# A change to a kernel

A Trainium2 kernel in raw Bass. Each change is traced through the code before it is run; then its result is given, and at the end why.

## The inputs

From the reference program:

~~~python
kernel_name = 'mk_xattn_ffn_d4_seqx_r8_2cd600'
~~~

The reference program's inputs, by name, type and shape:

~~~text
x: float32 [8, 128, 512]
ctx_4096: float32 [8, 128, 512]
mask_1x1xSxS2_ff0: float32 [1, 1, 128, 128]
L0_xattn_Wq: float32 [4096, 512]
L0_xattn_Wk: float32 [1024, 512]
L0_xattn_Wv: float32 [1024, 512]
L0_xattn_Wo: float32 [512, 4096]
L0_xattn_q_norm_w: float32 [128]
L0_xattn_k_norm_w: float32 [128]
L0_ffn_ln_w: float32 [512]
L0_ffn_gate_w: float32 [1792, 512]
L0_ffn_up_w: float32 [1792, 512]
L0_ffn_down_w: float32 [512, 1792]
L1_xattn_Wq: float32 [512, 512]
L1_xattn_Wk: float32 [512, 128]
L1_xattn_Wv: float32 [512, 128]
L1_xattn_Wo: float32 [512, 512]
L1_ffn_base_W: float32 [512, 512]
L1_ffn_router_W: float32 [8, 512]
L1_ffn_lora_A: float32 [8, 512, 16]
L1_ffn_lora_B: float32 [8, 16, 512]
L2_xattn_Wq: float32 [512, 4096]
L2_xattn_Wk: float32 [512, 512]
L2_xattn_Wv: float32 [512, 512]
L2_xattn_Wo: float32 [4096, 512]
L2_ffn_w_gate: float32 [1376, 512]
L2_ffn_w_up: float32 [1376, 512]
L2_ffn_w_down: float32 [512, 1376]
L3_xattn_Wq: float32 [512, 512]
L3_xattn_bq: float32 [512]
L3_xattn_Wk: float32 [512, 512]
L3_xattn_bk: float32 [512]
L3_ffn_W_res: float32 [16, 512]
L3_ffn_W_pre: float32 [4, 512]
L3_ffn_W_post: float32 [4, 512]
L3_ffn_H_res_base: float32 [4, 4]
L3_ffn_H_pre_base: float32 [4]
L3_ffn_H_post_base: float32 [4]
L3_ffn_gate: float32 [1]
L3_ffn_W_branch: float32 [128, 128]
~~~

## The kernel

This version passes the check below. Parts that the changes do not touch are left out, as marked.

~~~python
from contextlib import ExitStack
import numpy as np
import concourse.bass as bass
from concourse import mybir
F32 = mybir.dt.float32
F32R = mybir.dt.float32r
ALU = mybir.AluOpType
ACT = mybir.ActivationFunctionType
AX = mybir.AxisListType
P = 128
NB = 8
TOK = NB * P
D = 512
KC = D // P
HALF = TOK // 2
LN_EPS = 1e-5
RMS3_EPS = 1.1920929e-07
# ... lines 18 to 24 left out
def f32(ap):
    return ap.bitcast(F32)
def mm3(pe, out, stationary, moving, first, last):
    (sh, sl), (mh, ml) = stationary, moving
    pe.matmul(out, sh, mh, start=first, stop=False)
    pe.matmul(out, sh, ml, start=False, stop=False)
    return pe.matmul(out, sl, mh, start=False, stop=last)
class Named:
    pass
class Scope:
    def __init__(self, nc, M, ctx, prefix):
        self.nc, self.M, self.ctx, self.prefix = nc, M, ctx, prefix
        self.primed = False
    def sb(self, name, shape, dtype=F32):
        return self.ctx.enter_context(self.nc.sbuf_tensor(f"{self.prefix}_{name}", shape, dtype))
    def pair(self, name, shape):
        return self.sb(name + "_hi", shape, F32R), self.sb(name + "_lo", shape, F32R)
    def sems(self, names, primed=False, by_sync=None):
        sems = [self.nc.alloc_semaphore(name=f"{self.prefix}_{n}") for n in names.split()]
        self.M.used_semaphores.extend(sems)
        if by_sync is not None:
            by_sync.extend(sems)
        for sem in sems if primed else []:
            self.nc.gpsimd.sem_inc(sem, 1)
            self.primed = True
        return sems
# ... lines 51 to 57 left out
        self.M.joint = ExitStack()
# ... lines 59 to 63 left out
def part(pair, *index):
    return pair[0][index], pair[1][index]
def tile_of(b):
    return slice(b * P, (b + 1) * P)
def tile4(c):
    return slice(4 * c * P, 4 * (c + 1) * P)
def load_stage(nc, M, x):
    with ExitStack() as ctx:
        S = Scope(nc, M, ctx, "load")
# ... lines 73 to 79 left out
        def _(pool):
# ... lines 81 to 84 left out
            pool.affine_select(out=M.ident[:], in_=M.ident[:], compare_op=ALU.not_equal, fill=1.0,
                               base=0, pattern=[[-1, P]], channel_multiplier=1).then_inc(s.made, 1)
# ... lines 87 to 91 left out
def norm_stage(nc, M, name, rms_eps=None, feature_scale=None, load_scale=None, keep_rms=None, xn=None,
               normalize=True, turn=True, prefetch=None, context=None):
    with ExitStack() as ctx:
        S = Scope(nc, M, ctx, name)
        s = Named()
        s.stats, s.aggregated, s.pow_step, s.rstd_ready = S.sems("stats aggregated pow_step rstd_ready")
        s.normed, s.turned, s.hi_made, s.split, s.scale_loaded = S.sems("normed turned hi_made split scale_loaded")
        xn = xn if xn is not None else S.sb("xn", [P, NB, D])
        mv = S.sb("mv", [P, NB, 2])
        shifted = S.sb("shifted", [P, NB])
        rstd = S.sb("rstd", [P, NB])
        sq = S.sb("sq", [P, NB])
        rms = keep_rms if keep_rms is not None else S.sb("rms", [P, NB])
        both = S.sb("both", [P, NB])
        factor = both if rms_eps is not None and keep_rms is None else rstd
        bank = [M.bank[i] for i in range(4)]
# ... lines 108 to 122 left out
            def step(ins):
                ins.then_inc(s.pow_step, 1)
                steps[0] += 1
                pool.wait_ge(s.pow_step, steps[0])
# ... lines 127 to 210 left out
    sems = [nc.alloc_semaphore(name=f"{prefix}_{name}") for name in names.split()]
    n.stats, n.aggregated, n.pow_step, n.factor_ready, n.normed, n.turned, n.hi, n.split = sems
    M.used_semaphores.extend(sems)
    n.steps = 0
    n.base = 0
# ... lines 216 to 219 left out
    later.normed, later.turned, later.hi, later.split = n.normed, n.turned, n.hi, n.split
    later.steps = n.steps
    later.base = n.base + NB
    return later
def seam_stats(dve, M, n, b, added, value):
    dve.wait_ge(added, value)
    dve.bn_stats(M.stats[:, b, :], M.x[:, b, :]).then_inc(n.stats, 1)
    dve.wait_ge(n.stats, n.base + b + 1)
    dve.bn_aggr(M.mv[:, b, :], M.stats[:, b, :]).then_inc(n.aggregated, 1)
def seam_factors(pool, M, n, first, last, rms_eps=None):
    at = slice(first, last)
    def step(ins):
        ins.then_inc(n.pow_step, 1)
        n.steps += 1
        pool.wait_ge(n.pow_step, n.steps)
    variance, rstd, sq = M.mv[:, at, 1], M.factor[:, at], M.sq[:, at]
    pool.wait_ge(n.aggregated, n.base + last)
    step(pool.tensor_scalar(sq, variance, LN_EPS, None, ALU.add))
    if rms_eps is None:
        pool.tensor_tensor(rstd, sq, M.neg_half[:, at], ALU.pow).then_inc(n.factor_ready, last - first)
        return
    step(pool.tensor_tensor(rstd, sq, M.neg_half[:, at], ALU.pow))
    step(pool.tensor_tensor(sq, rstd, rstd, ALU.mult))
    step(pool.tensor_tensor(sq, sq, variance, ALU.mult))
# ... lines 244 to 264 stand in the diff
def seam_turn(pe, M, n, b, xn, bank):
    pe.wait_ge(n.normed, n.base + b + 1)
    for c in range(KC):
        last = pe.transpose(bank[:, tile_of(c)], xn[:, tile_of(c)], M.ident[:])
    last.then_inc(n.turned, 1)
def seam_hi(act, M, n, b, bank):
    act.wait_ge(n.turned, n.base + b + 1)
    act.activation(M.nT[0][:, :, tile_of(b)], bank.rearrange("p (c t) -> p c t", c=KC), ACT.Copy).then_inc(n.hi, 1)
def seam_lo(dve, M, n, b, bank):
    dve.wait_ge(n.hi, n.base + b + 1)
    dve.tensor_tensor(M.nT[1][:, :, tile_of(b)], bank.rearrange("p (c t) -> p c t", c=KC),
                      f32(M.nT[0][:, :, tile_of(b)]), ALU.subtract).then_inc(n.split, 1)
def attn0_stage(nc, M, A, ln_w):
# ... lines 278 to 282 left out
    with ExitStack() as ctx:
        S = Scope(nc, M, ctx, "a0")
# ... lines 285 to 290 left out
        s.kv_loaded, s.q_loaded, s.o_loaded, s.small_loaded = S.sems("kv_loaded q_loaded o_loaded small_loaded")
# ... lines 292 to 306 left out
        M.n1 = n
        s.first_hi, s.first_split, s.first_loaded, s.scale_loaded = S.sems("first_hi first_split first_loaded scale_loaded")
        M.first_split = s.first_split
# ... lines 310 to 324 left out
        probs = S.sb("probs", [P, QUAD, P])
        neg_max = S.sb("neg_max", [P, QUAD])
        sums = S.sb("sums", [P, QUAD])
        inv_sums = S.sb("inv_sums", [P, QUAD])
        pT = S.pair("pT", [P, QUAD * P])
        oT = S.pair("oT", [P, QUAD, P])
        B_Y, B_KV, B_Q, B_QT, B_PT, B_O = M.bank[0:6]
        SCORES = M.psum[:, 6:8, :].rearrange("p b (h k) -> p b h k", h=QUAD)
# ... lines 333 to 340 left out
        s.masked, s.pT_split, s.oT_split, s.y_added = S.sems("masked pT_split oT_split y_added", primed=True)
        s.kv_made, s.q_made, s.y_made = S.sems("kv_made q_made y_made", primed=True)
        block = S.joint_block()
        M.block = block
        M.attn0_made = (s.y_made, primed(GROUPS // 2 - 1, UNITS, UNITS))
        M.attn0_added = (s.y_added, primed(GROUPS // 2 - 1, UNITS, UNITS))
# ... lines 347 to 432 left out
            def step(i, u, first=False):
                score(i, u)
                if units_from(i, u) > 1:
                    project_kv(i, u + 1)
                if not first:
                    project_out(i, u - 1)
                if units_from(i, u) > 2:
                    project_q(i, u + 2, (0, 1))
                if ends(i, u):
                    pe.wait_ge(s.masked, primed(i, UNITS, u))
                    pe.wait_ge(s.v_split, primed(i, UNITS, u + 1))
                    for b, bank in enumerate(EARLY):
                        seam_turn(pe, M, n, b, raw_o[:, b], bank)
                turn_p(i, u)
                if units_from(i, u) > 1:
                    turn_kq(i, u + 1)
                if units_from(i, u) > 2:
                    project_q(i, u + 2, (2,))
                weigh_v(i, u)
                if units_from(i, u) > 2:
                    project_q(i, u + 2, (3,))
# ... lines 454 to 461 left out
        def _(act):
# ... lines 463 to 491 left out
            def step(i, u, first=False):
                act.wait_ge(s.max_ready, nth(i, UNITS, u + 1))
                for h in range(QUAD):
                    act.activation(probs[:, h, :], probs[:, h, :], ACT.Exp, bias=neg_max[:, h:h + 1],
                                   accum_out=sums[:, h:h + 1]).then_inc(s.exped, 1)
                if units_from(i, u) > 1:
                    read_kv(i, u + 1)
                if ends(i, u):
                    for b in range(2):
                        seam_hi(act, M, n, b, EARLY[b])
                act.wait_ge(s.p_turned, nth(i, UNITS, u + 1))
                act.activation(pT[0][:], B_PT[:], ACT.Copy).then_inc(s.pT_hi, 1)
                if ends(i, u):
                    for b in range(2, 4):
                        seam_hi(act, M, n, b, EARLY[b])
                if units_from(i, u) > 1:
                    read_turned(i, u + 1)
                act.wait_ge(s.pv_made, nth(i, UNITS, u + 1))
                act.activation(oT[0][:], B_O.rearrange("p (h t) -> p h t", h=QUAD), ACT.Copy).then_inc(s.oT_hi, 1)
                c = next_chunk(i, u)
                if c is not None:
                    act.wait_ge(s.first_loaded, 16)
                    act.wait_ge(s.scale_loaded, 16)
                    act.activation(M.wide[0][:, 0, tile4(c)], M.raw[:, tile4(c)], ACT.Copy,
                                   scale=ln_w[:, c:c + 1]).then_inc(s.first_hi, 1)
                k, t = u // NB + 1, u % NB
                if units_from(i, u) > NB:
                    if t in Q_STEPS:
                        hi_q(i, k, t - Q_STEPS[0])
                    if t in O_STEPS:
                        hi_o(i, k, t - O_STEPS[0])
                    if t == 0:
                        hi_kv(i, k)
                if units_from(i, u) > 2:
                    read_q(i, u + 2)
# ... lines 527 to 549 left out
            def step(i, u):
                if units_from(i, u) > 1:
                    k_factor(i, u + 1)
                if units_from(i, u) > 2:
                    q_factor(i, u + 2)
# ... lines 555 to 656 left out
def attn1_weights(nc, M, A, S):
    W = Named()
    W.raw_v = S.sb("raw_v", [P, KC, P])
    W.arena = S.sb("raw_qk", [P, 4 * KC * 2 * P])
    raw_qk = W.arena[:].rearrange("p (g c w n) -> p g c w n", g=4, c=KC, w=2)
    W.raw_o = M.raw_o[:].rearrange("p (g n) -> p g n", g=4)
    W.head_mask = S.sb("head_mask", [P, QUAD])
    W.w_q = S.pair("w_q", [P, KC, P])
    W.first = S.sb("w_vk", [P, 4 * KC * P], F32R)
    w_v_hi, w_v_lo, w_k_hi, w_k_lo = (W.first[:, tile4(i)].rearrange("p (c n) -> p c n", c=KC) for i in range(4))
    W.w_v, W.w_k = (w_v_hi, w_v_lo), (w_k_hi, w_k_lo)
    names = "v_loaded mask_loaded qk_loaded o_loaded v_hi w_split wk_hi wk_split first_wq_hi first_wq_split"
    (W.v_loaded, W.mask_loaded, W.qk_loaded, W.o_loaded, W.v_hi, W.w_split, W.wk_hi, W.wk_split, W.first_wq_hi,
     W.first_wq_split) = S.sems(names)
    HD, HEADS = 16, 8
# ... lines 672 to 713 left out
    W.q_columns, W.load, W.hi, W.lo = q_columns, load, (hi_v, hi_k, hi_q), (lo_v, lo_k, lo_q)
    return W
def ffn0_stage(nc, M, A, ln_w, W, n2):
# ... lines 717 to 721 left out
    with ExitStack() as ctx:
        S = Scope(nc, M, ctx, "f0")
# ... lines 724 to 734 left out
        xn = S.sb("xn", [P, 4, D])
        w_d = S.pair("w_d", [P, CH, D])
        hT = S.pair("hT", [P, CH, TOK])
        gated = S.sb("gated", [P, 2, HALF])
        prod = S.sb("prod", [P, 2, HALF])
        s.gu_hi, s.d_hi, s.g_made = S.sems("gu_hi d_hi g_made")
        s.gated, s.h_hi, s.h_split = S.sems("gated h_hi h_split")
        to_prime = []
        s.gu_split, s.d_split, s.multiplied, s.y_added = S.sems("gu_split d_split multiplied y_added", by_sync=to_prime)
        s.u_made, s.y_made = S.sems("u_made y_made", by_sync=to_prime)
        G, U, Y = (M.bank[1], M.bank[0]), M.bank[2:4], M.bank[4:8]
# ... lines 746 to 883 left out
def ffn1_weights(nc, M, A, S, arena, first):
    W = Named()
    MID, E = 128, 8
    W.raw_base = arena[:, 0:KC * D].rearrange("p (c n) -> p c n", c=KC)
    W.raw_b = arena[:, KC * D:KC * D + D]
    W.raw_mid = arena[:, (KC + 1) * D:(KC + 1) * D + KC * (MID + E)].rearrange("p (c n) -> p c n", c=KC)
    W.expert = S.sb("expert", [P, E])
    W.w_mid = first[:, 0:KC * 2 * (MID + E)].rearrange("p (c s n) -> p c s n", c=KC, s=2)
    names = "mid_loaded base_loaded b_loaded expert_loaded mid_hi mid_split"
    W.mid_loaded, W.base_loaded, W.b_loaded, W.expert_loaded, W.mid_hi, W.mid_split = S.sems(names)
# ... lines 894 to 898 left out
    def hi(act):
        act.wait_ge(W.mid_loaded, 16)
        act.activation(W.w_mid[:, :, 0], W.raw_mid, ACT.Copy).then_inc(W.mid_hi, 1)
    def lo(dve):
        dve.wait_ge(W.mid_hi, 1)
        dve.tensor_tensor(W.w_mid[:, :, 1], W.raw_mid, f32(W.w_mid[:, :, 0]), ALU.subtract).then_inc(W.mid_split, 1)
    W.load, W.hi, W.lo = load, hi, lo
    return W
def attn1_stage(nc, M, A, W, n, W3, n3):
# ... lines 908 to 910 left out
    HEADS = P // HD
    SCALE = HD ** -0.5
    with ExitStack() as ctx:
        S = Scope(nc, M, ctx, "a1")
# ... lines 915 to 917 left out
        xn = S.sb("xn", [P, NB, D])
        kM = tuple(t[:].rearrange("p s (i t) -> p (s i) t", t=TOK) for t in M.wide)
        probs = M.raw[:].rearrange("p (i h k) -> p i h k", i=2, h=HEADS)
# ... lines 921 to 927 left out
        pT = S.sb("pT", [P, HEADS, P])
# ... lines 929 to 941 left out
        s.q_split, s.y_made, s.y_added = S.sems("q_split y_made y_added", by_sync=to_prime)
        K_BANK, Q_BANK = M.bank[2], M.bank[3]
        PT, O, Y = M.psum[:, 4:6, :], M.bank[6], M.bank[7]
        TURNED_V = M.psum[:, 6:8, :]
        scores = M.psum[:, 0:2, :].rearrange("p j (h k) -> p j h k", k=P)
# ... lines 947 to 950 left out
        TURNED_X = [M.bank[i] for i in (4, 5, 6, 7, 3, 0, 1, 4)]
        pT_copied = (s.pT_low_copied, s.pT_high_copied)
        block = M.block
        M.attn1_made = (s.y_made, primed(LAST, NB, NB))
# ... lines 955 to 1031 left out
            def step(c, b):
                if steps_on(c, b):
                    score(c, b + 1)
                turn_p(c, b)
                if b and piece_of(c, b):
                    piece, half = piece_of(c, b)
                    project_q(c, piece, (half,))
                if b >= 2:
                    project_out(c, b - 2)
                weigh_v(c, b)
                if b:
                    turn_o(c, b - 1)
# ... lines 1044 to 1116 left out
            def step(c, b):
                t = b % NB
                if b >= 2:
                    hi_oT(c, b - 2)
                act.wait_ge(s.p_turned, nth(c, 2 * NB, 2 * b + 1))
                if b:
                    act.wait_ge(s.o_made, nth(c, NB, b))
                act.activation(pT[:, 0:QUAD], PT[:, 0].rearrange("p (h q) -> p h q", q=P),
                               ACT.Copy).then_inc(s.pT_low_copied, 1)
                if b == 0:
                    hi_k(1)
                if steps_on(c, b):
                    exps(c, b + 1, 0)
                    exps(c, b + 1, 1)
                if t == 2 or t == 6 and c is not LAST:
                    hi_q(c, piece_of(c, b)[0])
                if t == 1:
                    hi_o(c, b // NB)
                if t == 3 and c is not LAST:
                    hi_wq(c, b // NB + 1)
# ... lines 1137 to 1168 left out
            def step(c, b):
                t = b % NB
                if t == 1:
                    pool.wait_ge(s.o_hi, nth(c, 1, b // NB + 1))
                    pool.tensor_tensor(w_o[1][:], raw_o[:, bass.ds(c + b // NB, 1), :].rearrange("p j n -> p (j n)"),
                                       f32(w_o[0][:]), ALU.subtract).then_inc(s.o_split, 1)
                if t == 3 and c is not LAST:
                    j = b // NB + 1
                    for chunk in range(CHUNKS):
                        pool.wait_ge(s.wq_hi, nth(c, CHUNKS, CHUNKS * (j - 1) + chunk + 1))
                        to, of = q_columns(w_q[1], chunk, c + j)
                        pool.tensor_tensor(to, of, f32(q_columns(w_q[0], chunk, 0)[0]), ALU.subtract).then_inc(s.wq_split, 1)
# ... lines 1181 to 1220 left out
            def step(c, b):
                t = b % NB
                if b:
                    normalize_o(c, b - 1)
                if b >= 2:
                    lo_oT(c, b - 2)
                if steps_on(c, b):
                    row_max(c, b + 1, 0)
                    row_max(c, b + 1, 1)
                dve.wait_ge(s.p_turned, nth(c, 2 * NB, 2 * b + 2))
                if b:
                    dve.wait_ge(s.o_made, nth(c, NB, b))
                dve.tensor_copy(pT[:, QUAD:], PT[:, 1].rearrange("p (h q) -> p h q", q=P)).then_inc(s.pT_high_copied, 1)
                if b == 0:
                    lo_k(1)
                if b >= 2:
                    add_y(c, b - 2)
                if t == 2 or t == 6 and c is not LAST:
                    lo_q(c, piece_of(c, b)[0])
# ... lines 1240 to 1265 left out
def ffn1_stage(nc, M, A, W, n):
    E, R = 8, 16
# ... lines 1268 to 1270 left out
        S = Scope(nc, M, ctx, "f1")
        s = Named()
        raw_base, raw_b, expert = W.raw_base, W.raw_b, W.expert
        xn = M.raw_o[:].rearrange("p (b n) -> p b n", b=4)
# ... lines 1275 to 1279 left out
        logits = mid[:, :, MID:MID + E]
# ... lines 1281 to 1294 left out
        s.mid_weighted, s.turned, s.mT_hi, s.mT_split, s.y_made = S.sems("mid_weighted turned mT_hi mT_split y_made")
        [s.y_added] = S.sems("y_added")
        block = M.block
        Y = M.bank[4:8] + M.bank[0:2]
        TURNED_X = {b: M.bank[2 + b % 2] for b in range(4, NB)}
# ... lines 1300 to 1366 left out
            def step(ins):
                ins.then_inc(s.routed, 1)
                steps[0] += 1
                dve.wait_ge(s.routed, steps[0])
# ... lines 1371 to 1411 left out
            def lo(b):
                dve.wait_ge(s.mT_hi, b + 1)
                dve.tensor_tensor(mT[1][:, b % 2, :], M.bank[2 + b % 2][:, 0:P], f32(mT[0][:, b % 2, :]),
                                  ALU.subtract).then_inc(s.mT_split, 1)
# ... lines 1416 to 1422 left out
def attn2_stage(nc, M, A):
# ... lines 1424 to 1428 left out
    N = 2 * NB
# ... lines 1430 to 1432 left out
    with ExitStack() as ctx:
        S = Scope(nc, M, ctx, "a2")
# ... lines 1435 to 1459 left out
        probs = S.sb("probs", [P, QUAD, KEYS])
        neg_max = S.sb("neg_max", [P, QUAD])
        sums = S.sb("sums", [P, QUAD])
        inv_sums = S.sb("inv_sums", [P, QUAD])
        pT = tuple(t[:, 1, 2 * D:].rearrange("p (j n) -> p j n", j=2) for t in M.wide)
# ... lines 1465 to 1471 left out
        s.exped, s.pT_split, s.oT_split, s.y_added = S.sems("exped pT_split oT_split y_added", primed=True)
        s.kvp_split, s.q_made, s.y_made, s.kvp_made = S.sems("kvp_split q_made y_made kvp_made", primed=True)
        PROJ = M.bank[0:2]
        SC, PT, O, Y = M.psum[:, 2:4, :], M.psum[:, 4:6, :], M.bank[6], M.bank[7]
        block = S.block()
        scores = SC.rearrange("p j (h k) -> p (j h) k", k=KEYS)
# ... lines 1478 to 1747 left out
def context_side(nc, M, A, S):
    L3 = Named()
    SCALE = 1.0 / float(np.sqrt(D))
    first, second, third = (slice(9 + KC * i, 9 + KC * (i + 1)) for i in range(3))
    L3.w_slots = slice(9, 9 + 2 * KC)
    L3.w = (M.weights[:, first, :], M.weights[:, second, :])
    L3.combined = M.weights[:, first, :]
    L3.side = (M.weights[:, third, :], M.weights[:, second, :])
    L3.LATE = 1
    spread = M.weights[:, 21, :].rearrange("p (k n) -> p k n", k=KC)
    L3.features = [M.weights[:, slot, :] for slot in (9, 10, 11, 12, 22, 23, 0, 1)]
    L3.early_xn = [M.weights[:, slot, :] for slot in (2, 3, 4, 5)]
    L3.bias = S.sb("bias", [P, 2, KC])
    L3.bias_product = S.sb("bias_product", [P, KC])
    L3.ones = S.sb("ones", [P, P])
    L3.side_bias = S.sb("side_bias", [P, KC])
    L3.key_weights = S.sb("key_weights", [P, KC])
    L3.both_biases = S.sb("both_biases", [P, 1])
    L3.key_bias = (S.sb("key_bias", [P, HALF])[:], M.weights[:, 21, :])
# ... lines 1767 to 1770 left out
     L3.f_loaded) = S.sems(names)
    L3.ctx_loaded = (ctx_loaded, ctx_late_loaded)
# ... lines 1773 to 1778 left out
        L3.w_by_d = (M.weights[:, third, :], buffer)
        L3.cT = (M.weights[:, second, :], buffer)
# ... lines 1781 to 1849 left out
        half, c = n // KC, n % KC
# ... lines 1851 to 1865 left out
        act.activation(L3.key_bias[half], KEY_MADE, ACT.Identity, scale=SCALE,
                       bias=L3.both_biases[:]).then_inc(L3.key_copied, 1)
# ... lines 1868 to 1900 left out
def ffn2_stage(nc, M, A, L3, n6):
# ... lines 1902 to 1906 left out
    X, G, U, SG, O = range(5)
    with ExitStack() as ctx:
        S = Scope(nc, M, ctx, "f2")
        T = Named()
# ... lines 1911 to 1982 left out
        with ExitStack() as first:
# ... lines 1984 to 2101 left out
            def _(act):
                def hi(v):
                    act.wait_ge(s.turned, v + 1)
                    if v >= 2:
                        act.wait_ge(s.made, 2 * (v - 1))
                    act.activation(wT[0][:, v % 2], TURN[v % 2].rearrange("p (c n) -> p c n", c=KC),
                                   ACT.Copy).then_inc(s.w_hi, 1)
# ... lines 2109 to 2146 left out
                for u in range(UNITS):
# ... lines 2148 to 2157 left out
                    if u == C2 + 1:
# ... lines 2159 to 2161 left out
                        act.activation(gm[:, 1:2], gm[:, 1:2], ACT.Identity, scale=65536.0,
                                       bias=T.const[:, 2:3]).then_inc(s.gm_act, 1)
# ... lines 2164 to 2186 left out
            def _(dve):
                steps = [0]
                def step(ins):
                    ins.then_inc(s.param_step, 1)
                    steps[0] += 1
                    dve.wait_ge(s.param_step, steps[0])
# ... lines 2193 to 2197 left out
                def params(n, factor=None):
                    dve.wait_ge(s.top_turned, n + 1)
                    highest, lowest = both[:, n, 0:1], both[:, n, 1:2]
                    inverse, scale, limit = (q[:, n, i:i + 1] for i in range(3))
# ... lines 2202 to 2223 left out
                def lo(v):
                    dve.wait_ge(s.w_hi, v + 1)
                    dve.tensor_tensor(wT[1][:, v % 2], TURN[v % 2].rearrange("p (c n) -> p c n", c=KC),
                                      f32(wT[0][:, v % 2]), ALU.subtract).then_inc(s.w_split, 1)
# ... lines 2228 to 2235 left out
                def gated(c):
# ... lines 2237 to 2261 left out
                mean = mv[:, :, 0].unsqueeze(1).to_broadcast([P, 2, NB])
# ... lines 2263 to 2268 left out
                def normalise(b):
                    dve.tensor_scalar(xn[:, b, :], M.x[:, b, :], mv[:, b, 0:1], rstd[:, b:b + 1],
                                      ALU.subtract, ALU.mult).then_inc(s.normed, 1)
# ... lines 2272 to 2462 left out
def attn3_stage(nc, M, A, L3, n, S, W, n7):
    s = Named()
    late_xn = S.sb("xn", [P, 4, D])
    nT = S.sb("nT", [P, NB, D])
    scores = S.sb("scores", [P, 2, P])
    neg_max = S.sb("neg_max", [P, 2])
    sums = S.sb("sums", [P, 2])
    inv_sums = S.sb("inv_sums", [P, 2])
    probs = S.sb("probs", [P, 2, P])
    pT = S.sb("pT", [P, 2, P])
# ... lines 2473 to 2485 stand in the diff
            if b < 2:
                pe.wait_ge(M.ffn2_added, b + 1)
            else:
                pe.wait_ge(n.hi, n.base + b - 1)
# ... lines 2490 to 2530 stand in the diff
            act.wait_ge(n.turned, n.base + b + 1)
            act.activation(nT[:, b, :], TURNED_X[b % 2], ACT.Copy).then_inc(n.hi, 1)
        def exps(b):
            act.wait_ge(s.max_ready, b + 1)
            if b >= 2:
                act.wait_ge(s.turned, b - 1)
                act.wait_ge(s.inverted, b - 1)
            act.activation(probs[:, b % 2, :], scores[:, b % 2, :], ACT.Exp, bias=neg_max[:, b % 2:b % 2 + 1], scale=-1.0,
                           accum_out=sums[:, b % 2:b % 2 + 1]).then_inc(s.exped, 1)
        def copy_p(b):
# ... lines 2541 to 2550 stand in the diff
        for b in range(NB):
            if b + 2 < NB:
                copy_x(b + 2)
# ... lines 2554 to 2559 stand in the diff
            dve.wait_ge(s.scored, b + 1)
            if b == 0:
# ... lines 2562 to 2568 stand in the diff
            dve.wait_ge(s.exped, b + 1)
            dve.reciprocal(inv_sums[:, b % 2:b % 2 + 1], sums[:, b % 2:b % 2 + 1]).then_inc(s.inverted, 1)
        def add_y(b):
            dve.wait_ge(s.inverted, b + 1)
            dve.wait_ge(s.y_made, b + 1)
            dve.scalar_tensor_tensor(out=M.x[:, b, :], in0=Y[b % 2], scalar=inv_sums[:, b % 2:b % 2 + 1],
                                     in1=M.x[:, b, :], op0=ALU.mult, op1=ALU.add).then_inc(s.y_added, 1)
            seam_stats(dve, M, n7, b, s.y_added, b + 1)
        for b in range(4):
            seam_normalise(dve, M, n, b, xn[b])
        M.add_ffn2(4)
        M.add_ffn2(5)
# ... lines 2581 to 2610 stand in the diff
        sp.dma_start(raw_w[:], A["L3_ffn_W"]).then_inc(W.w_loaded, 16)
        sp.dma_start(W.raw_b[:], A["L3_ffn_W_branch"]).then_inc(W.b_loaded, 16)
# ... lines 2613 to 2627 stand in the diff
    ACT_STREAMS = 2
    SLOTS = 4
# ... lines 2630 to 2638 stand in the diff
        scaled_E = S.sb("scaled_E", [P, NB, NS, NS])
        peak = S.sb("peak", [P, NB, NS])
# ... lines 2641 to 2647 left out
        H = S.sb("H", [P, NB, NS * NS])
        pp = S.sb("pp", [P, NB, 2, NS])
        pp_peak = S.sb("pp_peak", [P, NB, 2])
        parts = S.sb("parts", [P, NB, NS, P])
# ... lines 2652 to 2668 stand in the diff
            half.stepped, half.steps = half_steps[number], 0
            half.number, half.tiles = number, slice(number * NB // 2, (number + 1) * NB // 2)
# ... lines 2671 to 2678 stand in the diff
        def along_cols(small):
            return small[:].unsqueeze(2).to_broadcast([P, NB, NS, NS])
# ... lines 2681 to 2683 left out
        def _(sp):
            for b in range(NB):
                sp.wait_ge(s.mixed, b + 1)
                sp.dma_start(out[b], M.x[:, b, :]).then_inc(s.stored, 16)
# ... lines 2688 to 2709 stand in the diff
                    last = pe.matmul(XT[:, b, :], parts[:, b, n, :], M.ident[:], start=n == 0, stop=n == NS - 1)
            last.then_inc(s.turned, 1)
            pe.wait_ge(V.b_loaded, 16)
            pe.wait_ge(s.xT_copied, 1)
            for b in range(NB):
                last = pe.matmul(YB[:, b, :], xT[:, b, :], raw_b[:], start=True, stop=True)
            last.then_inc(s.y_made, 1)
            pe.wait_ge(s.branch_made, NB)
            for b in range(NB):
                pe.matmul(MIX[b], M.ident[:], branch[:, b].rearrange("p n c -> p (n c)"), start=True, stop=False)
            for u, (b, j) in enumerate(ACT_UNITS):
                pe.wait_ge(s.stream_made, u + 1)
                pe.matmul(MIX[b], M.ident[:], streams[:, u % SLOTS].rearrange("p n c -> p (n c)"),
# ... lines 2723 to 2734 stand in the diff
                for half in HALVES:
                    act.wait_ge(s.less_max, 2 * k + half.number + 1)
                    act.activation(E[:, half.tiles], L[:, half.tiles], ACT.Exp).then_inc(s.exped, 1)
                for half in HALVES:
                    act.wait_ge(s.summed, 2 * k + half.number + 1)
# ... lines 2740 to 2755 stand in the diff
                            last = act.activation(branch[:, b, j, :], YB[:, b, :], ACT.Copy, scale=pp[:, b, 1, j:j + 1])
                        last.then_inc(s.branch_made, 1)
# ... lines 2758 to 2763 left out
            for u, (b, j) in enumerate(ACT_UNITS):
                if u >= SLOTS:
                    act.wait_ge(s.stream_added, u - SLOTS + 1)
                for n in range(NS):
                    last = act.activation(streams[:, u % SLOTS, n, :], xn[:, b, tile_of(j)], ACT.Copy,
                                          scale=H[:, b, NS * n + j:NS * n + j + 1])
                last.then_inc(s.stream_made, 1)
        @block.vector
        def _(dve):
            steps = [0]
            def step(ins):
# ... lines 2775 to 2794 stand in the diff
            dve.tensor_tensor(pp[:], pre_post, pp_peak[:].unsqueeze(3).to_broadcast([P, NB, 2, NS]),
                              ALU.subtract).then_inc(s.pp_less, 1)
            step(dve.tensor_scalar(L[:].rearrange("p b i j -> p b (i j)"), logits[:, :, 0:NS * NS], 10.0, None, ALU.mult))
            dve.wait_ge(s.pp_exped, 1)
            step(dve.tensor_reduce(pp_peak[:], pp[:], AX.X, ALU.add))
            step(dve.reciprocal(pp_peak[:], pp_peak[:]))
            dve.tensor_tensor(pp[:], pp[:], pp_peak[:].unsqueeze(3).to_broadcast([P, NB, 2, NS]),
                              ALU.mult).then_inc(s.pp_ready, 1)
            for k in range(2):
# ... lines 2804 to 2808 left out
                for half in HALVES:
                    if k:
                        dve.wait_ge(s.stepped, half.number + 1)
# ... lines 2812 to 2828 left out
            for n, iterations in enumerate(BLOCKS):
                ends = n == len(BLOCKS) - 1
                dve.wait_ge(s.kernel_made, n + 1)
                for k in range(iterations):
# ... lines 2833 to 2852 left out
                    for half in HALVES:
                        dve.wait_ge(half.stepped, half.steps)
                        half_step(half, dve.reciprocal(by_col[:, half.tiles], col_sum[:, half.tiles]))
                for half in HALVES:
                    dve.wait_ge(half.stepped, half.steps)
# ... lines 2858 to 2862 left out
                step(dve.tensor_tensor(L[:], L[:], along_rows(log_row), ALU.add))
                dve.wait_ge(s.log_col_made, n + 1)
                dve.tensor_tensor(L[:], L[:], along_cols(log_col), ALU.add).then_inc(s.L_updated, 1)
            step(dve.tensor_tensor(scaled_E[:], E[:], along_cols(by_col), ALU.mult))
            H4 = H[:].rearrange("p b (i j) -> p b i j", j=NS)
            step(dve.scalar_tensor_tensor(out=H4, in0=scaled_E[:], scalar=gate[:], in1=along_rows(by_row),
# ... lines 2869 to 2874 stand in the diff
                        if k:
                            dve.wait_ge(s.scaled, NS * (NS - ACT_STREAMS) * b + NS * (k - 1) + n + 1)
                        x = M.x[:, b, tile_of(n)]
                        dve.scalar_tensor_tensor(out=x, in0=xn[:, b, tile_of(j)], scalar=H[:, b, NS * n + j:NS * n + j + 1],
                                                 in1=x, op0=ALU.mult, op1=ALU.add).then_inc(s.scaled, 1)
            def add_streams(b):
                dve.wait_ge(s.scaled, NS * (NS - ACT_STREAMS) * (b + 1))
                dve.wait_ge(s.stream_added, ACT_STREAMS * (b + 1))
                dve.tensor_tensor(M.x[:, b, :], M.x[:, b, :], MIX[b], ALU.add).then_inc(s.mixed, 1)
# ... lines 2884 to 2899 left out
def program(nc, A, out, stages=STAGES):
    with ExitStack() as ctx:
# ... lines 2902 to 2916 left out
        psum = ctx.enter_context(nc.psum_tensor("banks", [P, 8, 512], F32))
# ... lines 2918 to 2941 left out
        with ExitStack() as back:
            L = Scope(nc, M, back, "l3")
            M.weights = L.sb("weights", [P, 2 * C2 + 2, D])
            L3 = context_side(nc, M, A, L)
            n6 = seam_semaphores(nc, M, "n6")
            V = ffn3_weights(nc, M, A, Scope(nc, M, back, "w7"))
            L3.load_next = V.load
            ffn2_stage(nc, M, A, L3, n6)
# ... lines 2950 to 2956 stand in the diff
def column_blocks(w, n):
    k, m = w.shape
    return w.reshape(k // P, P, n, m // n).transpose(2, 1, 0, 3)
def row_blocks(w, n):
    k, m = w.shape
    return w.reshape(n, k // n // P, P, m).transpose(0, 2, 1, 3)
def lay_out(I):
# ... lines 2964 to 2993 left out
    base = np.concatenate([I["L3_ffn_H_res_base"].reshape(-1), I["L3_ffn_H_pre_base"], I["L3_ffn_H_post_base"]])
# ... lines 2995 to 3009 left out
~~~

## The check

Each version is built for the chip and then run in the instruction-level simulator with its race detector on. The run must end, and the outputs must be finite and agree with the reference within bounds. A version can fail by a data race, a semaphore race, a deadlock, NaN or inf, wrong values, a read of memory that it has not written, or a refusal by the build. The simulator fills memory that was never written with NaN and refuses most reads of bytes that still belong to an earlier tile.

## Change 1, to the kernel above

~~~diff
--- before.py
+++ after.py
@@ -244,21 +244,22 @@
     step(pool.tensor_scalar(sq, sq, rms_eps, None, ALU.add))
     step(pool.tensor_tensor(sq, sq, M.neg_half[:, at], ALU.pow))
     pool.tensor_tensor(rstd, rstd, sq, ALU.mult).then_inc(n.factor_ready, last - first)
-def seam_factors_and_rms(pool, M, n, first, last, rms_eps, rms, rms_ready):
+def last_factors(pool, M, n, first, last, rms_eps, W):
     at = slice(first, last)
     def step(ins):
         ins.then_inc(n.pow_step, 1)
         n.steps += 1
         pool.wait_ge(n.pow_step, n.steps)
-    variance, rstd, sq = M.mv[:, at, 1], M.factor[:, at], M.sq[:, at]
+    mean, variance, rstd, sq = M.mv[:, at, 0], M.mv[:, at, 1], M.factor[:, at], M.sq[:, at]
+    both, shift = W.logit_factor[:, at], W.shift[:, at]
     pool.wait_ge(n.aggregated, n.base + last)
+    step(pool.tensor_scalar(both, variance, 1.0 + rms_eps, rms_eps * LN_EPS, ALU.mult, ALU.add))
+    pool.tensor_tensor(both, both, M.neg_half[:, at], ALU.pow).then_inc(W.logit_factor_ready, last - first)
     step(pool.tensor_scalar(sq, variance, LN_EPS, None, ALU.add))
     pool.tensor_tensor(rstd, sq, M.neg_half[:, at], ALU.pow).then_inc(n.factor_ready, last - first)
+    step(pool.tensor_scalar(shift, mean, -1.0, None, ALU.mult))
     pool.wait_ge(n.factor_ready, n.base + last)
-    step(pool.tensor_tensor(sq, rstd, rstd, ALU.mult))
-    step(pool.tensor_tensor(sq, sq, variance, ALU.mult))
-    step(pool.tensor_scalar(sq, sq, rms_eps, None, ALU.add))
-    pool.tensor_tensor(rms[:, at], sq, M.neg_half[:, at], ALU.pow).then_inc(rms_ready, last - first)
+    pool.tensor_tensor(shift, shift, rstd, ALU.mult).then_inc(W.shift_ready, last - first)
 def seam_normalise(dve, M, n, b, xn):
     dve.wait_ge(n.factor_ready, n.base + b + 1)
     dve.tensor_scalar(xn, M.x[:, b, :], M.mv[:, b, 0:1], M.factor[:, b:b + 1], ALU.subtract, ALU.mult).then_inc(n.normed, 1)
@@ -2473,13 +2474,18 @@
     s.scored, s.max_ready = S.sems("scored max_ready")
     s.exped, s.inverted, s.turned, s.pT_copied = S.sems("exped inverted turned pT_copied")
     s.y_made, s.y_added = S.sems("y_made y_added")
+    s.new_turned, s.new_copied, W.logits_made = S.sems("new_turned new_copied logits_made")
     block = M.block
-    TURNED_X, Y, SCORES, PT = M.bank[2:4], M.bank[4:6], M.bank[6:8], M.bank[0:2]
+    N = W.w.shape[2]
+    TURNED_X, Y, NEW_TURNED = M.bank[2:4], M.bank[6:8], M.bank[0:2]
+    SCORES = [M.bank[4][:, tile_of(i)] for i in range(2)]
+    PT = [M.bank[5][:, tile_of(i)] for i in range(2)]
+    SUMS, W.logits = M.bank[4][:, 2 * P:], M.bank[5][:, 2 * P:2 * P + NB * N]
     xn = L3.early_xn + [late_xn[:, b, :] for b in range(4)]
     @block.gpsimd
     def _(pool):
-        seam_factors_and_rms(pool, M, n7, 0, 4, RMS3_EPS, W.rms, W.rms_ready)
-        seam_factors_and_rms(pool, M, n7, 4, NB, RMS3_EPS, W.rms, W.rms_ready)
+        for first, last in ((0, 4), (4, NB - 1), (NB - 1, NB)):
+            last_factors(pool, M, n7, first, last, RMS3_EPS, W)
     @block.tensor
     def _(pe):
         def turn_x(b):
@@ -2490,41 +2496,66 @@
             seam_turn(pe, M, n, b, xn[b], TURNED_X[b % 2])
         def score(b):
             pe.wait_ge(n.hi, n.base + b + 1)
-            if b < 2:
-                pe.wait_ge(M.ffn2_added, 4 + b + 1)
-            else:
+            if b == 0:
+                pe.wait_ge(M.ffn2_added, 3)
+            if b >= 2:
                 pe.wait_ge(s.max_ready, b - 1)
             G = L3.side[b // 4]
             for k in range(KC):
-                last = pe.matmul(SCORES[b % 2][:, 0:P], nT[:, b, tile_of(k)], G[:, k, tile_of(b % 4)],
+                last = pe.matmul(SCORES[b % 2], nT[:, b, tile_of(k)], G[:, k, tile_of(b % 4)],
                                  start=k == 0, stop=k == KC - 1)
             last.then_inc(s.scored, 1)
         def turn_p(b):
             pe.wait_ge(s.exped, b + 1)
+            if b == 0:
+                pe.wait_ge(M.ffn2_added, 4)
             if b >= 2:
                 pe.wait_ge(s.pT_copied, b - 1)
-            pe.transpose(PT[b % 2][:, 0:P], probs[:, b % 2, :], M.ident[:]).then_inc(s.turned, 1)
+            pe.transpose(PT[b % 2], probs[:, b % 2, :], M.ident[:]).then_inc(s.turned, 1)
         def weigh(b):
             if b == 0:
                 pe.wait_ge(L3.f_loaded, 16 * NB)
             pe.wait_ge(s.pT_copied, b + 1)
             if b < 2:
-                pe.wait_ge(M.ffn2_added, 2 + b + 1)
+                pe.wait_ge(M.ffn2_added, 4 + b + 1)
             else:
                 pe.wait_ge(s.y_added, b - 1)
             pe.matmul(Y[b % 2], pT[:, b % 2], L3.features[b], start=True, stop=True).then_inc(s.y_made, 1)
+        def turn_new(b):
+            pe.wait_ge(s.y_added, b + 1)
+            if b < 2:
+                pe.wait_ge(M.ffn2_added, 6 + b + 1)
+            else:
+                pe.wait_ge(s.new_copied, b - 1)
+            for c in range(KC):
+                last = pe.transpose(NEW_TURNED[b % 2][:, tile_of(c)], M.x[:, b, tile_of(c)], M.ident[:])
+            last.then_inc(s.new_turned, 1)
+        def logits(b):
+            if b == 0:
+                pe.wait_ge(W.w_centred, 1)
+            pe.wait_ge(s.new_copied, b + 1)
+            for k in range(KC):
+                last = pe.matmul(W.logits[:, b * N:(b + 1) * N], nT[:, b, tile_of(k)], W.w[:, k, :],
+                                 start=k == 0, stop=k == KC - 1)
+            last.then_inc(W.logits_made, 1)
         turn_x(0)
         turn_x(1)
         score(0)
+        W.sum_weights(pe, L3.ones, SUMS)
         for b in range(NB):
             if b + 2 < NB:
                 turn_x(b + 2)
-            if b == 0:
-                pe.wait_ge(M.ffn2_added, NB)
             turn_p(b)
             if b + 1 < NB:
                 score(b + 1)
             weigh(b)
+            if b >= 1:
+                turn_new(b - 1)
+            if b >= 2:
+                logits(b - 2)
+        logits(NB - 2)
+        turn_new(NB - 1)
+        logits(NB - 1)
     @block.scalar
     def _(act):
         def copy_x(b):
@@ -2541,10 +2572,12 @@
             act.wait_ge(s.turned, b + 1)
             if b >= 2:
                 act.wait_ge(s.y_made, b - 1)
-            act.activation(pT[:, b % 2, :], PT[b % 2][:, 0:P], ACT.Copy).then_inc(s.pT_copied, 1)
+            act.activation(pT[:, b % 2, :], PT[b % 2], ACT.Copy).then_inc(s.pT_copied, 1)
+        def copy_new(b):
+            act.wait_ge(s.new_turned, b + 1)
+            act.activation(nT[:, b, :], NEW_TURNED[b % 2], ACT.Copy).then_inc(s.new_copied, 1)
         W.open_gate(act)
         act.preload_act_table_set("natural_log_exp_and_others")
-        W.hi(act)
         copy_x(0)
         copy_x(1)
         exps(0)
@@ -2554,6 +2587,9 @@
             copy_p(b)
             if b + 1 < NB:
                 exps(b + 1)
+            if b >= 1:
+                copy_new(b - 1)
+        copy_new(NB - 1)
     @block.vector
     def _(dve):
         def row_max(b):
@@ -2562,7 +2598,7 @@
                 dve.wait_ge(L3.key_copied, 2)
             if b >= 2:
                 dve.wait_ge(s.exped, b - 1)
-            dve.tensor_tensor_reduce(scores[:, b % 2, :], SCORES[b % 2][:, 0:P], L3.key_bias[b // 4][:, tile_of(b % 4)],
+            dve.tensor_tensor_reduce(scores[:, b % 2, :], SCORES[b % 2], L3.key_bias[b // 4][:, tile_of(b % 4)],
                                      -1.0, 3.0e38, ALU.add, ALU.min,
                                      accum_out=neg_max[:, b % 2:b % 2 + 1]).then_inc(s.max_ready, 1)
         def invert(b):
@@ -2581,30 +2617,29 @@
         row_max(0)
         M.add_ffn2(6)
         M.add_ffn2(7)
-        W.lo(dve)
+        W.centre(dve)
         for b in range(NB):
-            if b + 4 < NB:
-                seam_normalise(dve, M, n, b + 4, xn[b + 4])
             if b + 1 < NB:
                 row_max(b + 1)
             invert(b)
             add_y(b)
-            if b in (6, 7):
-                for t in (2 * b - 12, 2 * b - 11):
-                    seam_normalise(dve, M, n7, t, W.xn[:, t, :])
+            if b + 4 < NB:
+                seam_normalise(dve, M, n, b + 4, xn[b + 4])
 def ffn3_weights(nc, M, A, S):
     NS = 4
     N = NS * NS + 2 * NS
     W = Named()
-    W.rms = S.sb("rms", [P, NB])
+    W.logit_factor = S.sb("logit_factor", [P, NB])
+    W.shift = S.sb("shift", [P, NB])
     raw_w = S.sb("raw_w", [P, KC, N])
     W.raw_b = S.sb("raw_b", [P, P])
     W.base = S.sb("base", [P, N])
     W.gate = S.sb("gate", [P, 1])
     W.eye = S.sb("eye", [P, NS * NS])
-    W.w = S.pair("w", [P, KC, N])
-    names = "w_loaded b_loaded small_loaded gated w_hi w_split rms_ready"
-    W.w_loaded, W.b_loaded, W.small_loaded, W.gated, W.w_hi, W.w_split, W.rms_ready = S.sems(names)
+    W.w = S.sb("w", [P, KC, N])
+    names = "w_loaded b_loaded small_loaded gated w_summed w_centred logit_factor_ready shift_ready"
+    (W.w_loaded, W.b_loaded, W.small_loaded, W.gated, W.w_summed, W.w_centred, W.logit_factor_ready,
+     W.shift_ready) = S.sems(names)
     def load(sp):
         for t, name in ((W.gate, "L3_ffn_gate"), (W.base, "L3_ffn_base"), (W.eye, "eye")):
             sp.dma_start(t[:], A[name]).then_inc(W.small_loaded, 16)
@@ -2613,15 +2648,19 @@
     def open_gate(act):
         act.wait_ge(W.small_loaded, 48)
         act.activation(W.gate[:], W.gate[:], ACT.Sigmoid).then_inc(W.gated, 1)
-    def hi(act):
-        act.wait_ge(W.w_loaded, 16)
-        act.activation(W.w[0][:], raw_w[:], ACT.Copy).then_inc(W.w_hi, 1)
-    def lo(dve):
-        dve.wait_ge(W.w_hi, 1)
-        dve.tensor_tensor(W.w[1][:], raw_w[:], f32(W.w[0][:]), ALU.subtract).then_inc(W.w_split, 1)
-    W.load, W.open_gate, W.hi, W.lo = load, open_gate, hi, lo
+    def sum_weights(pe, ones, bank):
+        W.sums = bank[:, 0:N]
+        pe.wait_ge(W.w_loaded, 16)
+        for k in range(KC):
+            last = pe.matmul(W.sums, ones[:], raw_w[:, k, :], start=k == 0, stop=k == KC - 1)
+        last.then_inc(W.w_summed, 1)
+    def centre(dve):
+        dve.wait_ge(W.w_summed, 1)
+        dve.scalar_tensor_tensor(out=W.w[:], in0=W.sums.unsqueeze(1).to_broadcast([P, KC, N]), scalar=-1.0 / D,
+                                 in1=raw_w[:], op0=ALU.mult, op1=ALU.add).then_inc(W.w_centred, 1)
+    W.load, W.open_gate, W.sum_weights, W.centre = load, open_gate, sum_weights, centre
     return W
-def ffn3_stage(nc, M, A, out, V, seam):
+def ffn3_stage(nc, M, A, out, V):
     NS = 4
     W = NS * NS + 2 * NS
     BLOCKS = (17, 16, 16)
@@ -2630,9 +2669,8 @@
     with ExitStack() as ctx:
         S = Scope(nc, M, ctx, "f3")
         s = Named()
-        xn, rms, raw_b, base, gate, eye, w = V.xn, V.rms, V.raw_b, V.base, V.gate, V.eye, V.w
+        xn, raw_b, base, gate, eye = V.xn, V.raw_b, V.base, V.gate, V.eye
         keep = S.sb("keep", [P, 1])
-        logits_T = S.sb("logits_T", [W, TOK])
         logits = S.sb("logits", [P, NB, W])
         L = S.sb("L", [P, NB, NS, NS])
         E = S.sb("E", [P, NB, NS, NS])
@@ -2652,17 +2690,16 @@
         branch = S.sb("branch", [P, NB, NS, P])
         xT = S.sb("xT", [P, NB, P])
         streams = S.sb("streams", [P, SLOTS, NS, P])
-        s.logits_made, s.small = S.sems("logits_made small")
+        s.small, s.normed = S.sems("small normed")
         s.pp_less, s.pp_exped, s.less_max, s.exped = S.sems("pp_less pp_exped less_max exped")
         s.summed, s.logged, s.part_made, s.turned = S.sems("summed logged part_made turned")
         s.xT_copied, s.y_made, s.branch_made = S.sems("xT_copied y_made branch_made")
         s.pp_ready, s.H_ready, s.stored = S.sems("pp_ready H_ready stored")
         s.mixed, s.stream_made, s.stream_added = S.sems("mixed stream_made stream_added")
         [s.scaled] = S.sems("scaled")
-        s.peaked, s.logits_copied, s.logits_turned, s.stepped = S.sems("peaked logits_copied logits_turned stepped")
+        s.peaked, s.stepped = S.sems("peaked stepped")
         s.kernel_made, s.vectors_made = S.sems("kernel_made vectors_made")
         s.log_row_made, s.log_col_made, s.L_updated = S.sems("log_row_made log_col_made L_updated")
-        LOG_T = M.bank[5:7]
         HALVES = (Named(), Named())
         half_steps = S.sems("low_tiles_stepped high_tiles_stepped")
         for number, half in enumerate(HALVES):
@@ -2671,8 +2708,7 @@
         ACT_UNITS = [(b, j) for b in range(NB) for j in range(ACT_STREAMS)]
         MIX = M.bank
         block = M.block
-        TURNED_X = [M.bank[i] for i in (2, 3, 6, 7, 4, 1, 2, 3)]
-        LOG, YB = M.bank[0], M.psum[:, 1:3, :].rearrange("p a (b n) -> p (a b) n", n=P)
+        YB = M.psum[:, 1:3, :].rearrange("p a (b n) -> p (a b) n", n=P)
         XT = M.psum[:, 3:5, :].rearrange("p a (b n) -> p (a b) n", n=P)
         def along_rows(small):
             return small[:].unsqueeze(3).to_broadcast([P, NB, NS, NS])
@@ -2688,22 +2724,6 @@
             sp.wait_ge(s.stored, 16 * NB)
         @block.tensor
         def _(pe):
-            for b in range(NB):
-                if b >= 6:
-                    pe.wait_ge(seam.split, b - 5)
-                seam_turn(pe, M, seam, b, xn[:, b, :], TURNED_X[b])
-            pe.wait_ge(V.w_split, 1)
-            for half in range(2):
-                pe.wait_ge(seam.split, NB // 2 * (half + 1))
-                for k in range(KC):
-                    last = mm3(pe, LOG_T[half][0:W, :], part(w, slice(None), k),
-                               part(M.nT, slice(None), k, slice(half * HALF, (half + 1) * HALF)), k == 0, k == KC - 1)
-                last.then_inc(s.logits_made, 1)
-            for b in range(NB):
-                if b % 4 == 0:
-                    pe.wait_ge(s.logits_copied, b // 4 + 1)
-                last = pe.transpose(LOG[:, b * W:(b + 1) * W], logits_T[:, tile_of(b)], M.ident[0:W, 0:W])
-            last.then_inc(s.logits_turned, 1)
             for b in range(NB):
                 pe.wait_ge(s.part_made, b + 1)
                 for n in range(NS):
@@ -2723,12 +2743,12 @@
                           start=False, stop=j == ACT_STREAMS - 1).then_inc(s.stream_added, 1)
         @block.scalar
         def _(act):
-            for b in range(NB):
-                seam_hi(act, M, seam, b, TURNED_X[b])
-            for half in range(2):
-                act.wait_ge(s.logits_made, half + 1)
-                act.activation(logits_T[:, half * HALF:(half + 1) * HALF], LOG_T[half][0:W, :],
-                               ACT.Copy).then_inc(s.logits_copied, 1)
+            def normalise(b):
+                act.wait_ge(V.shift_ready, b + 1)
+                act.activation(xn[:, b, :], M.x[:, b, :], ACT.Identity, scale=M.factor[:, b:b + 1],
+                               bias=V.shift[:, b:b + 1]).then_inc(s.normed, 1)
+            for b in range(4):
+                normalise(b)
             act.wait_ge(s.pp_less, 1)
             act.activation(pp[:], pp[:], ACT.Exp).then_inc(s.pp_exped, 1)
             for k in range(2):
@@ -2740,16 +2760,20 @@
                     act.activation(total[:, half.tiles], total[:, half.tiles], ACT.Ln).then_inc(s.logged, 1)
             act.wait_ge(s.stepped, 4)
             act.activation(E[:], L[:], ACT.Exp).then_inc(s.kernel_made, 1)
+            for b in range(4, NB):
+                normalise(b)
             act.wait_ge(s.pp_ready, 1)
             for n in range(len(BLOCKS) - 1):
                 if n == 0:
                     for b in range(NB):
+                        act.wait_ge(s.normed, b + 1)
                         for j in range(NS):
                             last = act.activation(parts[:, b, j, :], xn[:, b, tile_of(j)], ACT.Copy,
                                                   scale=pp[:, b, 0, j:j + 1])
                         last.then_inc(s.part_made, 1)
                     act.wait_ge(s.turned, 1)
                     act.activation(xT[:], XT, ACT.Copy).then_inc(s.xT_copied, 1)
+                if n == 1:
                     act.wait_ge(s.y_made, 1)
                     for b in range(NB):
                         for j in range(NS):
@@ -2775,20 +2799,14 @@
                 ins.then_inc(s.small, 1)
                 steps[0] += 1
                 dve.wait_ge(s.small, steps[0])
-            for b in range(4):
-                seam_lo(dve, M, seam, b, TURNED_X[b])
-            for b in range(4, NB):
-                seam_normalise(dve, M, seam, b, xn[:, b, :])
-            for b in range(4, NB):
-                seam_lo(dve, M, seam, b, TURNED_X[b])
             dve.wait_ge(V.small_loaded, 48)
             dve.wait_ge(V.gated, 1)
             step(dve.tensor_scalar(keep[:], gate[:], -1.0, 1.0, ALU.mult, ALU.add))
             step(dve.tensor_scalar(eye[:], eye[:], keep[:], None, ALU.mult))
-            dve.wait_ge(s.logits_turned, 1)
-            dve.wait_ge(V.rms_ready, NB)
-            step(dve.tensor_tensor(logits[:], LOG[:, 0:NB * W].rearrange("p (b n) -> p b n", n=W),
-                                   rms[:].unsqueeze(2).to_broadcast([P, NB, W]), ALU.mult))
+            dve.wait_ge(V.logits_made, NB)
+            dve.wait_ge(V.logit_factor_ready, NB)
+            step(dve.tensor_tensor(logits[:], V.logits.rearrange("p (b n) -> p b n", n=W),
+                                   V.logit_factor[:].unsqueeze(2).to_broadcast([P, NB, W]), ALU.mult))
             step(dve.tensor_tensor(logits[:], logits[:], base[:].unsqueeze(1).to_broadcast([P, NB, W]), ALU.add))
             pre_post = logits[:, :, NS * NS:W].rearrange("p b (k n) -> p b k n", n=NS)
             step(dve.tensor_reduce(pp_peak[:], pre_post, AX.X, ALU.max))
@@ -2869,6 +2887,7 @@
                                           op0=ALU.mult, op1=ALU.mult))
             dve.tensor_tensor(H[:], H[:], eye[:].unsqueeze(1).to_broadcast([P, NB, NS * NS]), ALU.add).then_inc(s.H_ready, 1)
             dve.wait_ge(s.H_ready, 1)
+            dve.wait_ge(s.normed, NB)
             def scale_streams(b):
                 for k, j in enumerate(range(ACT_STREAMS, NS)):
                     for n in range(NS):
@@ -2950,7 +2969,7 @@
             n7 = next_seam(n6)
             V.xn = Scope(nc, M, back, "n7").sb("xn", [P, NB, D])
             attn3_stage(nc, M, A, L3, n6, Scope(nc, M, back, "a3"), V, n7)
-            ffn3_stage(nc, M, A, out, V, n7)
+            ffn3_stage(nc, M, A, out, V)
             M.joint.close()
 def kc_major(w):
     return w.reshape(-1, P, w.shape[1]).transpose(1, 0, 2)
~~~

### Trace

1. The diff in order.
- `last_factors` replaces `seam_factors_and_rms`. It writes `W.logit_factor`, `M.factor` and `W.shift`, in groups of 4, 3 and 1.
- attn3: scores move to two quarters of bank 4 and PT to two quarters of bank 5. Y moves to banks 6 and 7, new transposes to banks 0 and 1. Weight sums take bank 4 columns 256..279, logits bank 5 columns 256..447.
- attn3 PE gains `sum_weights`, `turn_new` and `logits`; ACT gains `copy_new`; DVE gains `centre`. `seam_normalise` moves to the end of each trip.
- Weights: the w pair becomes one fp32 tensor, centred.
- ffn3: turning, split and logits_T are removed. ACT makes xn, branches move to n == 1, and DVE waits `s.normed`.

2. Algebra. LN followed by RMS gives (x-mean)·(var + eps(var+LN_EPS))^-0.5. The line `1.0 + rms_eps, rms_eps * LN_EPS, ALU.mult, ALU.add` followed by pow produces exactly that. Removing the mean means x·(W - colsum/D): `ones` as stationary sums the partitions, four k chunks sum D, and scalar is `-1.0 / D`. This agrees if `L3.ones` holds 1.0; its fill is left out.

3. Pool ordering. Each dependent pair has a step between: `both` before its pow, and `sq` before its pow. `shift` is stepped and `factor_ready` waited before their product. Aggregated waits are base+4, +7 and +8, the factor count reaches base+4, +7 and +8, and logit and shift counts reach 4, 7 and 8. Could group 4..6 overwrite n6 factors still needed by the moved normalise? Normalise of 7 ends DVE trip 3, while aggregated base+7 follows `add_y(6)`. The overwrite comes later. Likewise mv[7] and x[7] are read on trip 3 and rewritten on trip 7, after y_made 8, which follows PE's turn of tile 7.

4. Handover from ffn2. The old waits give bank 2←1, 3←2, 4←3, 5←4, 6←5, 7←6, and 0 and 1 by 8. New waits are score(0)≥3, turn_p(0)≥4, weigh≥5 and 6, turn_new≥7 and 8. Every moved bank is covered under that mapping, and `sum_weights` follows the bank-4 wait on PE.

5. Deadlock trips. Trip 0: PE makes turn_x(2), turn_p(0), score(1), weigh(0); DVE runs row_max(1), invert(0), add_y(0), then normalise(4). PE needs tile 4 only on trip 2. Middle trip 3: turn_x(5) needs normalise(5) from DVE trip 1. turn_new(2) needs y_added 3 and new_copied 1; logits(1) needs new_copied 2, from ACT trip 2. Trip 5 needs tile 7, made on DVE trip 3. The tail runs logits(6), turn_new(7), logits(7), with ACT's final copy_new(7) between the last two. No cycle appears.

6. Reuse of `nT[:, b, :]`. Score(b) reads it before turn_new(b); matmuls complete in order, and copy_new waits `new_turned`. The new layout is feature by token in four chunks, so the logits matmul has shape [128,128] by [128,24]. M.x is next overwritten in ffn3 after `V.logits_made` 8 and `s.normed` 8, which covers both PE and ACT readers.

7. Bank 5: PE logits against ACT's `copy_p`. On trip b, weigh(b) waits pT_copied b+1 before logits(b-2), and ACT's next read needs turn_p(b+1), which PE issues after logits. Sharing this bank is ordered. Each logit group is complete before another `start` there, so clearing bits does no harm.

8. Bank 4: PE scores against DVE. Score(b+1) follows turn_p(b), which waits exped b+1, hence row_max(b) is finished. Scores against row_max are ordered.

9. Bank 4: are the sums ordered too? PE issues `score(0)` with scored=1, then immediately `W.sum_weights(pe, L3.ones, SUMS)`. Its only wait is `W.w_loaded` 16. DVE's `row_max(0)` waits scored 1 and key_copied 2, then reads bank 4 columns 0..127. PE writes columns 256..279 of the same bank on the same 128 partitions, with no semaphore either way. The Trainium skill's PSUM page says engines must be guarded by bank and quadrant; disjoint columns still collide.

10. The sums have a second opening. DVE order is row_max(0), add_ffn2(6), add_ffn2(7), `W.centre(dve)`. Centre reads bank 4 after w_summed 1. PE's turn_p(0) needs exped 1 (row_max(0) only) and ffn2_added 4. Score(1) needs only n.hi base+2, having neither the b == 0 nor the b >= 2 wait. It writes bank 4 columns 128..255 while centre may be reading 256..279. `w_centred` is first waited by logits(0), on trip 2, too late. By bytes these accesses are disjoint; by bank nothing separates them.

11. ffn3. XT's banks 3 and 4 are released through part_made, which follows pp_ready and all logits. YB waits xT_copied. Bank 5 logits are consumed before branch_made and MIX. ACT waits `s.normed` for each tile before parts. At n == 1 it waits y_made, available after xT_copied from n == 0; PE does not need branches earlier. These close.

12. Operands and space. Centre has one PSUM tensor input and one SBUF input. ACT takes [P,1] scale and bias. GpSimd touches SBUF only. Semaphores grow by eight new less six old; the full count cannot be formed. SBUF loses the logits_T row of 4 KiB.

13. The arithmetic, semaphore counts and buffer reuse hold. The standing fault is bank 4, shared without ordering first by sum_weights and row_max(0), then by score(1) and centre. A bank conflict is forecast, with real doubt: if the detector compares only bytes, the version would pass.

Verdict before the run: it fails with a data race (chance of passing: 45 in 100).

### Result

The version failed with a data race.

~~~text
PsumBankConflict: PSUM bank conflict (core 0): DVE READ(banks) and the earlier PE WRITE(banks) both use PSUM bank 4, partitions 0-31, and nothing orders them: the earlier instruction is PE instruction #11194 and engine DVE is only synchronized with PE instructions through #11190.
Prior Instruction I-15729 :  PE Matmult out=[dt.float32@banks_set+2304:[[4096, 128], [1, 24]]] in=[dt.float32@w7_raw_w_set+72:[[96, 128], [1, 24]], dt.float32@l3_ones_set:[[128, 128], [1, 128]]] start_tensor_calc=False stop_tensor_calc=True tile_size=(128, 128) tile_position=(0, 0)  update:S[w7_w_summed]++1
Current Instruction I-16055 : DVE TENSOR_TENSOR_REDUCE_ADD_MIN wait:S[l3_key_copied]>=2 out=[dt.float32@a3_scores_set:[[256, 128], [1, 128]], dt.float32@a3_neg_max_set:[[2, 128], [1, 1]]] in=[dt.float32@banks_set+2048:[[4096, 128], [1, 128]], dt.float32@l3_key_bias_set:[[512, 128], [1, 128]], 300000000000000000000000000000000000000, -1] isa_opcode=174 verify=True op_name=TENSOR_TENSOR_REDUCE_ADD_MIN rd1_en=True subdim=0 shape=CustomDveShape.TTSS imm2=0.0 row=2 perf_max=0 stateful=False 
~~~

## Trying a fix

Steps 9 and 10 found it. PE #11194 is the fourth `sum_weights` matmul; DVE's `row_max(0)` is synchronized through #11190, the end of `score(0)`. Hence `max_ready` 1 must precede the sums. Step 10's pair, `centre` against `score(1)`, needs `w_centred` 1 on PE.

~~~diff
--- before.py
+++ after.py
@@ -2499,4 +2499,6 @@
             if b == 0:
                 pe.wait_ge(M.ffn2_added, 3)
+            if b == 1:
+                pe.wait_ge(W.w_centred, 1)
             if b >= 2:
                 pe.wait_ge(s.max_ready, b - 1)
@@ -2542,4 +2544,5 @@
         turn_x(1)
         score(0)
+        pe.wait_ge(s.max_ready, 1)
         W.sum_weights(pe, L3.ones, SUMS)
         for b in range(NB):
~~~

The bank-4 order becomes `score(0)`, `row_max(0)`, sums, `centre`, `score(1)`. No cycle appears: `row_max(0)` needs only `score(0)` and ffn2's products, and `centre` needs the sums and two more `add_ffn2` calls. No semaphore, buffer or increment is added. The remaining risk is a second fault hidden behind the first, in ffn2's left-out bank uses, in the fill of `L3.ones` or in the later bounds on values; it looks moderate. Chance of passing: 83 in 100.

The patched version passed the check.

The run confirms that the patched version, not run on a chip, passes with the sums still in bank 4. It cures both pairings by real order. The second wait was not tested alone, so the run does not prove it necessary. Given up are overlaps: `turn_x(2)` now follows `row_max(0)`, and `score(1)` follows `add_ffn2(6)`, `add_ffn2(7)` and `centre`.

## Why change 1 failed

The deciding rule is in the message and in the Trainium skill's PSUM page: different engines must be ordered per bank and quadrant, not per address. Before the change there were no weight sums, and the scores were the only results that this stage's own matmuls put in banks 6 and 7, one bank per parity.

A chip could be harmed too: overlap in time raises `PSUM_COLLISION` and the read mostly returns wrong data. Not run on a chip.

The trace in hindsight. The forecast was right, and step 9 decided it.

Step 4 reaches a true conclusion in "Every moved bank is covered under that mapping", but the waits it lists do not prove it for bank 0. Its mapping frees bank 0 "by 8", but `turn_new(0)` on bank 0 waits for 7. What closes it is `s.y_added` 1, from `add_y(0)`, issued on DVE after `M.add_ffn2(7)`. The step also rests on left-out lines for which bank each addition reads.

The result settles the doubt in step 13: the checker works by bank, not only by bytes. Step 10's second fault is sound by the printed waits, but no run showed it: the first run stopped before it, and the patched version already orders that pair.

To carry over. When a change packs a new matmul result into unused columns of a PSUM bank, check that every other engine's access to that bank and quadrant is ordered with it by a semaphore. An increment attached to an earlier matmul does not cover the ones issued after it.
